# A change to a kernel

A Trainium2 kernel in Tile. Each change is traced through the code before it is run; then its result is given, and at the end why.

## The kernel

This version passes the check below. Parts that the changes do not touch are left out, as marked.

~~~python
import math
from contextlib import ExitStack
import concourse.bass as bass
import concourse.tile as tile
from concourse import bass_isa, mybir
from concourse._compat import with_exitstack
from concourse.masks import make_identity
F32 = mybir.dt.float32
I32 = mybir.dt.int32
AF = mybir.ActivationFunctionType
ALU = mybir.AluOpType
AX = mybir.AxisListType
P = 128
B, T, D = 4, 256, 512
S = 1601
NQ = T // P
NC = D // P
NT = B * NQ
LN_EPS = 1e-5
H0, L0 = 16, 32
LQ = 64
H1, KV, HD = 16, 4, 96
G = H1 // KV
S1 = T + S
R, E = 32, 8
LORA_SCALE = 16.0 / R
GATE_EPS = 1e-6
def splits(n, size):
    return [(a, min(size, n - a)) for a in range(0, n, size)]
@with_exitstack
def xattn_ffn_x2_kernel(
    ctx: ExitStack,
    tc: tile.TileContext,
    x: bass.AP,
    ctxT: bass.AP,
    wq_d: bass.AP,
    w_qk: bass.AP,
    wkv_d: bass.AP,
    wv_u: bass.AP,
    w0qT: bass.AP,
    scaleT: bass.AP,
    zeroT: bass.AP,
    b0: bass.AP,
    wqT: bass.AP,
    wkT: bass.AP,
    wvT: bass.AP,
    woT: bass.AP,
    w1T: bass.AP,
    b1: bass.AP,
    a_lo: bass.AP,
    b_lo: bass.AP,
    limes: bass.AP,
    limesT: bass.AP,
    out: bass.AP,
):
    nc = tc.nc
    const = ctx.enter_context(tc.tile_pool(name="const", bufs=1))
    big = ctx.enter_context(tc.tile_pool(name="big", bufs=1))
    work = ctx.enter_context(tc.tile_pool(name="work", bufs=2))
    small = ctx.enter_context(tc.tile_pool(name="small", bufs=4))
    psum = ctx.enter_context(
        tc.tile_pool(name="psum", bufs=1, space=bass.MemoryType.PSUM)
    )
    def ptile(name):
        return work.tile([P, 512], F32, tag="p", bufs=2, name=name)
# ... lines 66 to 78 stand in the diff
    held = tc.dram_tile([NT * P, D], F32, name="held")
    def load_x(b):
        for q in range(NQ):
            t = b * NQ + q
            xs[t] = work.tile([P, D], F32, tag="x", bufs=2 * NQ, name=f"x_{t}")
            nc.sync.dma_start(out=xs[t], in_=x[t * P : (t + 1) * P, :])
    def load_ctx(b):
        t = big.tile([P, NC, S], F32, tag="ctxT", name=f"ctxT_{b}")
        for c in range(NC):
# ... lines 88 to 100 stand in the diff
    wv_h = const.tile([P, H0, 33], F32, name="wv_h")
    nc.gpsimd.memset(wv_h, 0.0)
    for r in (0, 64):
        nc.sync.dma_start(
            out=wv_h[r : r + L0, :, 0:32], in_=wv_u.rearrange("l (h d) -> l h d", d=32)
        )
        nc.gpsimd.memset(wv_h[r + 32 : r + 33, :, 32:33], 1.0)
    b_rows = const.tile([R + 1, D], F32, name="b_rows")
    b0_sb = const.tile([P, D], F32, name="b0_sb")
# ... lines 110 to 116 stand in the diff
        sb = ptile(f"w0_scale_{c}")
        nc.sync.dma_start(out=sb, in_=scaleT[c : c + 1, :].to_broadcast([P, D]))
        wf = w0T[:, c, :]
        nc.vector.tensor_copy(wf, raw)
        nc.gpsimd.tensor_tensor(wf, wf, zb, ALU.subtract)
        nc.gpsimd.tensor_tensor(wf, wf, sb, ALU.mult)
    def load_weight(src, name):
        n = src.shape[1]
        k = src.shape[0] // P
        t = const.tile([P, k, n], F32, name=name)
        for c in range(k):
            nc.sync.dma_start(out=t[:, c, :], in_=src[c * P : (c + 1) * P, :])
        return t
    wvT_sb = load_weight(wvT, "wvT_sb")
    wkT_sb = load_weight(wkT, "wkT_sb")
    w1T_sb = load_weight(w1T, "w1T_sb")
    a_sb = const.tile([P, NC, R], F32, name="a_sb")
    nc.sync.dma_start(out=a_sb, in_=a_lo.rearrange("(c p) r -> p c r", p=P))
    nc.sync.dma_start(out=b_rows[0:R, :], in_=b_lo)
    nc.sync.dma_start(out=b_rows[R : R + 1, :], in_=b1)
    limesT_sb = const.tile([R, E], F32, name="limesT_sb")
    nc.sync.dma_start(out=limesT_sb, in_=limesT)
    limes_bd = const.tile([B * E, B, R], F32, name="limes_bd")
    nc.gpsimd.memset(limes_bd, 0.0)
    for b in range(B):
        nc.sync.dma_start(out=limes_bd[b * E : (b + 1) * E, b, :], in_=limes)
# ... lines 143 to 158 stand in the diff
                xn,
                xs[b * NQ + q],
                mv[:, q, 0:1],
                rstd[:, q : q + 1],
# ... lines 163 to 365 stand in the diff
                ps[:, : KV * HD],
                lhsT=src[:, c, a : a + P],
                rhs=wvT_sb[:, c, :],
# ... lines 369 to 382 stand in the diff
                ps[:HD, :w],
                lhsT=wkT_sb[:, c, kv * HD : (kv + 1) * HD],
                rhs=src[:, c, a : a + w],
# ... lines 386 to 481 stand in the diff
                ps[:R, :T],
                lhsT=a_sb[:, c, :],
                rhs=xnT[:, c, :],
# ... lines 485 to 491 stand in the diff
                ps[:, :E],
                lhsT=xnT[:, c, 1:T:2],
                rhs=w1T_sb[:, c, :E],
                start=(c == 0),
                stop=False,
# ... lines 497 to 508 stand in the diff
            lhsT=zT[:R, b * T + 1 : (b + 1) * T : 2],
            rhs=limesT_sb,
            start=True,
# ... lines 512 to 544 stand in the diff
    nc.gpsimd.partition_all_reduce(top, peak, P, bass_isa.ReduceOp.max)
    inv = small.tile([P, 2], F32, tag="inv", bufs=1, name="inv")
    nc.vector.tensor_scalar(inv, top, GATE_EPS, None, ALU.max)
    nc.vector.reciprocal(inv, inv)
    nc.vector.tensor_scalar(inv, inv, 0.5, None, ALU.mult)
    def gtile(name):
        return small.tile([P, B, E], F32, tag=name, bufs=1, name=name)
    def gcol(name):
        return small.tile([P, B], F32, tag=name, bufs=1, name=name)
    def wide(col):
        return col[:, :, None].to_broadcast([P, B, E])
    logits = gtile("logits")
    nc.vector.tensor_scalar(logits, gate[:, 0], inv[:, 0:1], None, ALU.mult)
    nc.vector.scalar_tensor_tensor(
        logits, gate[:, 1], inv[:, 1:2], logits, ALU.mult, ALU.add
    )
    lmax = gcol("lmax")
    nc.vector.tensor_reduce(lmax, logits, AX.X, ALU.max)
    nc.vector.tensor_tensor(logits, logits, wide(lmax), ALU.subtract)
    probs = gtile("probs")
    nc.scalar.activation(probs, logits, AF.Exp)
    psums = gcol("psums")
    nc.vector.tensor_reduce(psums, probs, AX.X, ALU.add)
    nc.vector.reciprocal(psums, psums)
    nc.vector.tensor_tensor(probs, probs, wide(psums), ALU.mult)
    ranked = gtile("ranked")
    for b in range(B):
        nc.vector.max(ranked[:, b, :], probs[:, b, :])
    sig = gtile("sig")
    nc.vector.tensor_tensor(
        sig, probs, ranked[:, :, 1:2].to_broadcast([P, B, E]), ALU.subtract
    )
    nc.scalar.activation(sig, sig, AF.Exp, scale=-2.0)
    nc.vector.tensor_scalar(sig, sig, 1.0, None, ALU.add)
    nc.vector.reciprocal(sig, sig)
    nc.vector.tensor_tensor(probs, probs, sig, ALU.mult)
    wsums = gcol("wsums")
    nc.vector.tensor_reduce(wsums, probs, AX.X, ALU.add)
    nc.vector.tensor_scalar(wsums, wsums, 1e-9, None, ALU.add)
    nc.vector.reciprocal(wsums, wsums)
    wts = ptile("wts")
    nc.gpsimd.memset(wts[:, :P], 0.0)
    nc.vector.tensor_tensor(
        wts[:, : B * E].rearrange("p (b e) -> p b e", b=B),
        probs,
        wide(wsums),
        ALU.mult,
    )
    ps = aux_psum("wts_tp")
    nc.tensor.transpose(ps[:, :P], wts[:, :P], ident)
    wtsT = ptile("wtsT")
    nc.vector.tensor_copy(wtsT[: B * E, :P], ps[: B * E, :P])
    mix = aux_psum("mix")
    for b in range(B):
        nc.tensor.matmul(
            mix[:R, b * P : (b + 1) * P],
            lhsT=limes_bd[:, b, :],
            rhs=wtsT[: B * E, :P],
# ... lines 603 to 605 left out
    pairs = zT[:R, :].rearrange("r (a s) -> r a s", s=2)
    nc.vector.scalar_tensor_tensor(
# ... lines 608 to 610 left out
        mix[:R, :, None].to_broadcast([R, B * P, 2]),
        ALU.mult,
        ALU.mult,
    )
    for t in range(NT):
        ps = aux_psum(f"out_ps_{t}")
        nc.tensor.matmul(
            ps,
            lhsT=zT[:, t * P : (t + 1) * P],
            rhs=b_rows[: R + 1, :],
# ... lines 621 to 623 left out
        y = work.tile([P, D], F32, tag="x", bufs=2 * NQ, name=f"y_{t}")
        nc.sync.dma_start(out=y, in_=held[t * P : (t + 1) * P, :])
        nc.vector.tensor_tensor(y, y, ps, ALU.add)
        nc.sync.dma_start(out=out[t * P : (t + 1) * P, :], in_=y)
def kernel(**inputs):
# ... lines 629 to 632 left out
    ins = [
        ("x", a["x"].reshape(B * T, D)),
        ("ctxT", a["ctx_4096"].transpose(0, 2, 1)),
        ("wq_d", a["L0_xattn_Wq_d"]),
        ("w_qk", a["L0_xattn_W_qk"]),
# ... lines 638 to 642 left out
        ("b0", a["L0_ffn_bias"].reshape(1, D)),
        ("wqT", a["L1_xattn_Wq"].T),
        ("wkT", a["L1_xattn_Wk"].T),
        ("wvT", a["L1_xattn_Wv"].T),
        ("woT", a["L1_xattn_Wo"].T),
        ("w1T", a["L1_ffn_W"].T),
        ("b1", a["L1_ffn_b"].reshape(1, D)),
# ... lines 650 to 655 left out
    arrays, args = {}, []
    for name, v in ins:
# ... lines 658 to 660 left out
        args.append(nc.dram_tensor(f"in_{name}", v.shape, dt, kind="ExternalInput").ap())
    args.append(nc.dram_tensor("out_0", (B * T, D), F32, kind="ExternalOutput").ap())
    with tile.TileContext(nc) as tc:
        xattn_ffn_x2_kernel(tc, *args)
    r = run_bass_kernel_spmd(nc, [arrays], core_ids=[0])
    return r.results[0]["out_0"].reshape(B, T, D)
~~~

## The check

Each version is built for the chip and then run in the instruction-level simulator with its race detector on. The run must end, and the outputs must be finite and agree with the reference within bounds. A version can fail by a data race, a semaphore race, a deadlock, NaN or inf, wrong values, a read of memory that it has not written, or a refusal by the build. The simulator fills memory that was never written with NaN and refuses most reads of bytes that still belong to an earlier tile. Tile gives a tile its slot at its first write; tiles of one tag take their slots in the order in which the code first writes them, while other ready work may be reordered; a deadlock over slots is found when the kernel is built.

## Change 1, to the kernel above

~~~diff
--- before.py
+++ after.py
@@ -66,13 +66,13 @@
     def s_psum(name):
         return psum.tile([P, 4, T], F32, tag="s", bufs=2, name=name)
     def o_psum(name):
-        return psum.tile([P, T], F32, tag="o", bufs=2, name=name)
+        return psum.tile([P, T], F32, tag="o", bufs=1, name=name)
+    def m_psum(name):
+        return psum.tile([P, 2, T], F32, tag="m", bufs=1, name=name)
     def aux_psum(name):
         return psum.tile([P, 512], F32, tag="aux", bufs=2, name=name)
     ident = const.tile([P, P], F32, name="ident")
     make_identity(nc, ident)
-    ones = const.tile([P, P], F32, name="ones")
-    nc.gpsimd.memset(ones, 1.0)
     neg_half = const.tile([P, NQ], F32, name="neg_half")
     nc.gpsimd.memset(neg_half, -0.5)
     xs = {}
@@ -88,13 +88,18 @@
             nc.sync.dma_start(out=t[:, c, :], in_=ctxT[b, c * P : (c + 1) * P, :])
         return t
     load_x(0)
-    wq_d_sb = const.tile([P, NC, LQ], F32, name="wq_d_sb")
-    nc.sync.dma_start(out=wq_d_sb, in_=wq_d.rearrange("(c p) n -> p c n", p=P))
-    w_qk_sb = const.tile([LQ, H0, 4, L0], F32, name="w_qk_sb")
+    wq_d_sb = const.tile([P, NC, 2, LQ], F32, name="wq_d_sb")
+    for r in range(2):
+        nc.sync.dma_start(
+            out=wq_d_sb[:, :, r, :], in_=wq_d.rearrange("(c p) n -> p c n", p=P)
+        )
+    w_qk_sb = const.tile([P, H0 // 2, 4, L0], F32, name="w_qk_sb")
     for r in range(4):
-        nc.sync.dma_start(
-            out=w_qk_sb[:, :, r, :], in_=w_qk.rearrange("q (h l) -> q h l", l=L0)
-        )
+        for k in range(2):
+            nc.sync.dma_start(
+                out=w_qk_sb[k * LQ : (k + 1) * LQ, :, r, :],
+                in_=w_qk.rearrange("q (k h l) -> k q h l", k=2, l=L0)[k],
+            )
     wkv_d_sb = const.tile([P, NC, L0], F32, name="wkv_d_sb")
     nc.sync.dma_start(out=wkv_d_sb, in_=wkv_d.rearrange("(c p) n -> p c n", p=P))
     first_ctx = load_ctx(0)
@@ -110,7 +115,7 @@
     nc.sync.dma_start(out=b0_sb, in_=b0.to_broadcast([P, D]))
     w0T = const.tile([P, NC, D], F32, name="w0T")
     for c in range(NC):
-        raw = work.tile([P, 512], I32, tag="S", bufs=7, name=f"w0_raw_{c}")
+        raw = work.tile([P, 512], I32, tag="S", bufs=8, name=f"w0_raw_{c}")
         nc.sync.dma_start(out=raw, in_=w0qT[c * P : (c + 1) * P, :])
         zb = ptile(f"w0_zero_{c}")
         nc.sync.dma_start(out=zb, in_=zeroT[c : c + 1, :].to_broadcast([P, D]))
@@ -143,16 +148,16 @@
     zT = const.tile([R + 1, B * T], F32, name="zT")
     nc.gpsimd.memset(zT[R : R + 1, :], 1.0)
     gate = const.tile([P, 2, B, E], F32, name="gate")
-    def layernorm_T(b, name):
-        xnT = work.tile([P, NC, T], F32, tag="xnT", bufs=2, name=f"xnT_{name}")
-        mv = small.tile([P, NQ, 2], F32, tag="mv", name=f"mv_{name}")
+    def ln_normal(b, name):
+        mv = small.tile([P, NQ, 2], F32, tag="mv", bufs=2, name=f"mv_{name}")
         for q in range(NQ):
-            st = small.tile([P, 6], F32, tag="st", name=f"st_{name}_{q}")
+            st = small.tile([P, 6], F32, tag="st", bufs=2, name=f"st_{name}_{q}")
             nc.vector.bn_stats(st, xs[b * NQ + q])
             nc.vector.bn_aggr(mv[:, q, :], st)
-        rstd = small.tile([P, NQ], F32, tag="rstd", name=f"rstd_{name}")
+        rstd = small.tile([P, NQ], F32, tag="rstd", bufs=2, name=f"rstd_{name}")
         nc.vector.tensor_scalar(rstd, mv[:, :, 1], LN_EPS, None, ALU.add)
         nc.gpsimd.tensor_tensor(rstd, rstd, neg_half, ALU.pow)
+        xns = []
         for q in range(NQ):
             xn = ptile(f"xn_{name}_{q}")
             nc.vector.tensor_scalar(
@@ -163,203 +168,138 @@
                 ALU.subtract,
                 ALU.mult,
             )
+            xns.append(xn)
+        return xns
+    def ln_transposed(name, xns):
+        xnT = work.tile([P, NC, T], F32, tag="xnT", bufs=2, name=f"xnT_{name}")
+        for q in range(NQ):
             tp = aux_psum(f"xn_tp_{name}_{q}")
             for c in range(NC):
                 nc.tensor.transpose(
-                    tp[:, c * P : (c + 1) * P], xn[:, c * P : (c + 1) * P], ident
+                    tp[:, c * P : (c + 1) * P], xns[q][:, c * P : (c + 1) * P], ident
                 )
-            nc.any.tensor_copy(
-                xnT[:, :, q * P : (q + 1) * P],
-                tp.rearrange("p (c t) -> p c t", c=NC),
-            )
+            dst = xnT[:, :, q * P : (q + 1) * P]
+            src = tp.rearrange("p (c t) -> p c t", c=NC)
+            if q == 0:
+                nc.scalar.copy(dst, src)
+            else:
+                nc.vector.tensor_copy(dst, src)
         return xnT
-    def softmax_T(name, groups, scores, scale):
-        tiles = []
-        mx = work.tile([P, 2, T], F32, tag="mx", bufs=2, name=f"mx_{name}")
-        for g, n in enumerate(groups):
-            ps = scores(g)
-            st = work.tile([P, 4, T], F32, tag="S", bufs=7, name=f"S_{name}_{g}")
-            nc.scalar.copy(st[:, :n, :], ps)
-            if g == 0:
-                nc.vector.tensor_tensor(mx, st[:, 0:2, :], st[:, 2:4, :], ALU.max)
-            else:
-                for a, w in splits(n, 2):
-                    nc.vector.tensor_tensor(
-                        mx[:, :w, :], mx[:, :w, :], st[:, a : a + w, :], ALU.max
-                    )
-            tiles.append(st)
-        nc.vector.tensor_tensor(mx[:, 0, :], mx[:, 0, :], mx[:, 1, :], ALU.max)
-        tp = aux_psum(f"mxT_{name}")
-        for q in range(NQ):
-            nc.tensor.transpose(
-                tp[:, q * P : (q + 1) * P], mx[:, 0, q * P : (q + 1) * P], ident
-            )
-        m = small.tile([P, NQ], F32, tag="m", name=f"m_{name}")
-        nc.vector.tensor_reduce(
-            m, tp[:, :T].rearrange("p (q k) -> p q k", q=NQ), AX.X, ALU.max
-        )
-        tp = aux_psum(f"mB_ps_{name}")
-        for q in range(NQ):
-            nc.tensor.transpose(
-                tp[:, q * P : (q + 1) * P], m[:, q : q + 1].to_broadcast([P, P]), ident
-            )
-        mb = work.tile([P, T], F32, tag="mB", bufs=2, name=f"mB_{name}")
-        nc.vector.tensor_copy(mb, tp[:, :T])
-        for st, n in zip(tiles, groups):
-            nc.vector.tensor_tensor(
-                st[:, :n, :],
-                st[:, :n, :],
-                mb[:, None, :].to_broadcast([P, n, T]),
-                ALU.subtract,
-            )
-            nc.scalar.activation(st[:, :n, :], st[:, :n, :], AF.Exp, scale=scale)
-        return tiles
     FULL = S // P
     DUP = (FULL + 1) * P - S
     ctx_at = [t * P for t in range(FULL)] + [S - P]
     NK0 = FULL + 1
-    def l0_latents(b, cT):
+    NK1 = NK0 + NQ
+    VW = HD + 1
+    key_at = ctx_at + [S + q * P for q in range(NQ)]
+    ORDER0 = [[0, 4, 1, 5], [2, 6, 3, 7], [8, 12, 9], [10, 11]]
+    GROUPS0 = [len(o) for o in ORDER0]
+    GROUPS1 = [4, 4, 4, 3]
+    st8 = [dict() for _ in range(B)]
+    def l0_latents(b):
+        cT = st8[b]["cT"]
         ps = aux_psum(f"ckv_ps_{b}")
+        for s in range(4):
+            for c in range(NC):
+                for r in range(4):
+                    t = 4 * s + r
+                    if t < NK0:
+                        nc.tensor.matmul(
+                            ps[r * L0 : (r + 1) * L0, s * P : (s + 1) * P],
+                            lhsT=wkv_d_sb[:, c, :],
+                            rhs=cT[:, c, ctx_at[t] : ctx_at[t] + P],
+                            start=(c == 0),
+                            stop=(c == NC - 1),
+                        )
         ckvT = work.tile([P, 4, P], F32, tag="ckvT", bufs=1, name=f"ckvT_{b}")
-        for r in range(4):
-            for s in range(4):
-                t = 4 * s + r
-                if t >= NK0:
-                    continue
-                for c in range(NC):
-                    nc.tensor.matmul(
-                        ps[r * L0 : (r + 1) * L0, s * P : (s + 1) * P],
-                        lhsT=wkv_d_sb[:, c, :],
-                        rhs=cT[:, c, ctx_at[t] : ctx_at[t] + P],
-                        start=(c == 0),
-                        stop=(c == NC - 1),
-                    )
         flat = ckvT.rearrange("p s k -> p (s k)")
         nc.gpsimd.memset(ckvT[:, 3, :], 0.0)
-        nc.any.tensor_copy(flat[:, : 3 * P], ps[:, : 3 * P])
-        nc.any.tensor_copy(flat[0:L0, 3 * P :], ps[0:L0, 3 * P :])
+        nc.scalar.copy(flat[:, : 3 * P], ps[:, : 3 * P])
+        nc.scalar.copy(flat[0:L0, 3 * P :], ps[0:L0, 3 * P :])
+        st8[b]["ckvT"] = ckvT
+    def l0_latents_T(b):
+        ckvT = st8[b]["ckvT"]
         ps = aux_psum(f"ckv_tp_{b}")
         for s in range(4):
             nc.tensor.transpose(ps[:, s * P : (s + 1) * P], ckvT[:, s, :], ident)
         ckv = work.tile([P, 16, 2, L0], F32, tag="ckv", bufs=1, name=f"ckv_{b}")
         nc.gpsimd.memset(ckv[:, :, 1, :], 1.0)
-        nc.any.tensor_copy(ckv[:, :, 0, :], ps.rearrange("p (t l) -> p t l", l=L0))
+        nc.scalar.copy(ckv[:, :, 0, :], ps.rearrange("p (t l) -> p t l", l=L0))
         nc.gpsimd.memset(ckv[0:DUP, FULL, :, :], 0.0)
-        return ckvT, ckv
-    def l0_attention(b, ckvT, ckv):
-        xnT = layernorm_T(b, f"a0_{b}")
+        st8[b]["ckv"] = ckv
+    def l0_query_latent(b):
+        xnT = ln_transposed(f"a0_{b}", st8[b]["xn"])
         ps = aux_psum(f"cq_ps_{b}")
         for c in range(NC):
             nc.tensor.matmul(
-                ps[:LQ, :T],
-                lhsT=wq_d_sb[:, c, :],
+                ps[:, :T],
+                lhsT=wq_d_sb[:, c, :, :].rearrange("p r n -> p (r n)"),
                 rhs=xnT[:, c, :],
                 start=(c == 0),
                 stop=(c == NC - 1),
             )
-        cqT = work.tile([LQ, T], F32, tag="cqT", bufs=1, name=f"cqT_{b}")
-        nc.any.tensor_copy(cqT, ps[:LQ, :T])
-        order = [[0, 4, 1, 5], [2, 6, 3, 7], [8, 12, 9], [10, 11]]
-        groups = [len(o) for o in order]
-        for hg in range(4):
-            qr = work.tile([P, 4, T], F32, tag="q", bufs=2, name=f"q0_{b}_{hg}")
-            for i in range(2):
-                ps = aux_psum(f"q0_ps_{b}_{hg}_{i}")
-                for j in range(2):
-                    h = hg * 4 + i * 2 + j
-                    nc.tensor.matmul(
-                        ps[:, j * T : (j + 1) * T],
-                        lhsT=w_qk_sb[:, h, :, :].rearrange("q r l -> q (r l)"),
-                        rhs=cqT,
-                        start=True,
-                        stop=True,
-                    )
-                nc.any.tensor_copy(
-                    qr[:, 2 * i : 2 * i + 2, :].rearrange("p j t -> p (j t)"), ps
-                )
-            oTs = []
-            for j in range(4):
-                h = hg * 4 + j
-                pss = {}
-                def scores(g):
-                    if g % 2 == 0:
-                        for e in (g, g + 1):
-                            pss[e] = s_psum(f"s0_{b}_{h}_{e}")
-                        for s in (2 * (g // 2), 2 * (g // 2) + 1):
-                            for r in range(4):
-                                t = 4 * s + r
-                                if t >= NK0:
-                                    continue
-                                e = g + r // 2
-                                rows = slice(r * L0, (r + 1) * L0)
-                                nc.tensor.matmul(
-                                    pss[e][:, 2 * (r % 2) + s % 2, :],
-                                    lhsT=ckvT[rows, s, :],
-                                    rhs=qr[rows, j, :],
-                                    start=True,
-                                    stop=True,
-                                )
-                    ps = pss[g]
-                    return ps[:, 0:4:2, :] if g == 3 else ps[:, : groups[g], :]
-                tiles = softmax_T(f"0_{b}_{h}", groups, scores, 1.0 / math.sqrt(L0))
-                po = o_psum(f"o0_{b}_{h}")
-                for par in range(2):
-                    run = [(e, i) for e in range(4) for i in range(groups[e])]
-                    run = [(e, i) for e, i in run if order[e][i] % 2 == par]
-                    for k, (e, i) in enumerate(run):
-                        nc.tensor.matmul(
-                            po[64 * par : 64 * par + 64, :],
-                            lhsT=ckv[:, order[e][i], :, :].rearrange("p o l -> p (o l)"),
-                            rhs=tiles[e][:, i, :],
-                            start=(k == 0),
-                            stop=(k == len(run) - 1),
-                        )
-                oT = work.tile([P, T], F32, tag="oT0", bufs=4, name=f"oT0_{b}_{h}")
-                nc.any.tensor_copy(oT, po)
-                oTs.append(oT)
-            for q in range(NQ):
-                ps = aux_psum(f"vu_ps_{b}_{hg}_{q}")
-                for j in range(4):
-                    nc.tensor.matmul(
-                        ps[:, j * 33 : (j + 1) * 33],
-                        lhsT=oTs[j][:, q * P : (q + 1) * P],
-                        rhs=wv_h[:, hg * 4 + j, :],
-                        start=True,
-                        stop=True,
-                    )
-                ov = ps[:, : 4 * 33].rearrange("p (h d) -> p h d", h=4)
-                den = small.tile([P, 4], F32, tag="den", name=f"den_{b}_{hg}_{q}")
-                nc.vector.reciprocal(den, ov[:, :, 32])
-                o = small.tile([P, 4, 32], F32, tag="o0", bufs=1, name=f"o0n_{b}_{hg}_{q}")
-                nc.vector.tensor_tensor(
-                    o, ov[:, :, 0:32], den[:, :, None].to_broadcast([P, 4, 32]), ALU.mult
-                )
-                xt = xs[b * NQ + q][:, hg * P : (hg + 1) * P]
-                nc.gpsimd.tensor_tensor(
-                    xt, xt, o.rearrange("p h d -> p (h d)"), ALU.add
-                )
-    def l0_ffn(b):
-        xnT = layernorm_T(b, f"f0_{b}")
+        cqT = work.tile([P, T], F32, tag="cqT", bufs=1, name=f"cqT_{b}")
+        nc.scalar.copy(cqT, ps[:, :T])
+        st8[b]["cqT"] = cqT
+    def l0_query(b, hg, i):
+        if i == 0:
+            st8[b]["q0", hg] = work.tile(
+                [P, 4, T], F32, tag="q", bufs=2, name=f"q0_{b}_{hg}"
+            )
+        qr = st8[b]["q0", hg]
+        ps = aux_psum(f"q0_ps_{b}_{hg}_{i}")
+        for j in range(2):
+            h = hg * 4 + i * 2 + j
+            rows = slice(h // 8 * LQ, (h // 8 + 1) * LQ)
+            nc.tensor.matmul(
+                ps[:, j * T : (j + 1) * T],
+                lhsT=w_qk_sb[rows, h % 8, :, :].rearrange("q r l -> q (r l)"),
+                rhs=st8[b]["cqT"][rows, :],
+                start=True,
+                stop=True,
+            )
+        nc.scalar.copy(qr[:, 2 * i : 2 * i + 2, :].rearrange("p j t -> p (j t)"), ps)
+    def l0_output(b, hg, q):
+        ps = aux_psum(f"vu_ps_{b}_{hg}_{q}")
+        for j in range(4):
+            nc.tensor.matmul(
+                ps[:, j * 33 : (j + 1) * 33],
+                lhsT=st8[b]["oT0", hg * 4 + j][:, q * P : (q + 1) * P],
+                rhs=wv_h[:, hg * 4 + j, :],
+                start=True,
+                stop=True,
+            )
+        ov = ps[:, : 4 * 33].rearrange("p (h d) -> p h d", h=4)
+        den = small.tile([P, 4], F32, tag="den", bufs=2, name=f"den_{b}_{hg}_{q}")
+        nc.vector.reciprocal(den, ov[:, :, 32])
+        o = small.tile([P, 4, 32], F32, tag="o0", bufs=2, name=f"o0n_{b}_{hg}_{q}")
+        nc.vector.tensor_tensor(
+            o, ov[:, :, 0:32], den[:, :, None].to_broadcast([P, 4, 32]), ALU.mult
+        )
+        xt = xs[b * NQ + q][:, hg * P : (hg + 1) * P]
+        nc.gpsimd.tensor_tensor(xt, xt, o.rearrange("p h d -> p (h d)"), ALU.add)
+    def l0_bias(b):
         for q in range(NQ):
             xt = xs[b * NQ + q]
             nc.gpsimd.tensor_tensor(xt, xt, b0_sb, ALU.add)
-            ps = aux_psum(f"f0_ps_{b}_{q}")
-            for c in range(NC):
-                nc.tensor.matmul(
-                    ps,
-                    lhsT=xnT[:, c, q * P : (q + 1) * P],
-                    rhs=w0T[:, c, :],
-                    start=(c == 0),
-                    stop=(c == NC - 1),
-                )
-            nc.vector.tensor_tensor(xt, xt, ps, ALU.add)
-    NK1 = NK0 + NQ
-    VW = HD + 1
-    def new_v(b):
+    def linear(b, q, xnT, w, name):
+        ps = aux_psum(f"{name}_{b}_{q}")
+        for c in range(NC):
+            nc.tensor.matmul(
+                ps,
+                lhsT=xnT[:, c, q * P : (q + 1) * P],
+                rhs=w[:, c, :],
+                start=(c == 0),
+                stop=(c == NC - 1),
+            )
+        xt = xs[b * NQ + q]
+        nc.vector.tensor_tensor(xt, xt, ps, ALU.add)
+    def new_values(b):
         v = work.tile([P, NK1, KV, VW], F32, tag="v", bufs=1, name=f"v_{b}")
         nc.gpsimd.memset(v[:, :, :, HD:VW], 1.0)
-        return v
-    def values(b, v, t, src, a):
+        st8[b]["v"] = v
+    def values(b, t, src, a):
+        v = st8[b]["v"]
         ps = aux_psum(f"v_ps_{b}_{t}")
         for c in range(NC):
             nc.tensor.matmul(
@@ -369,14 +309,18 @@
                 start=(c == 0),
                 stop=(c == NC - 1),
             )
-        nc.any.tensor_copy(
+        nc.scalar.copy(
             v[:, t, :, 0:HD], ps[:, : KV * HD].rearrange("p (k d) -> p k d", k=KV)
         )
         if t == FULL:
             nc.gpsimd.memset(v[0:DUP, t, :, :], 0.0)
-    def new_keys(b, kv):
-        return work.tile([HD, S1], F32, tag="kT", bufs=2, name=f"kT_{b}_{kv}")
-    def keys(b, kv, kT, src, a, w, at):
+    def ctx_values(b, t):
+        values(b, t, st8[b]["cT"], ctx_at[t])
+    def keys(b, kv, src, a, w, at):
+        if at == 0:
+            st8[b]["kT", kv] = work.tile(
+                [HD, S1], F32, tag="kT", bufs=2, name=f"kT_{b}_{kv}"
+            )
         ps = aux_psum(f"k_ps_{b}_{kv}_{at}")
         for c in range(NC):
             nc.tensor.matmul(
@@ -386,96 +330,72 @@
                 start=(c == 0),
                 stop=(c == NC - 1),
             )
-        nc.any.tensor_copy(kT[:, at : at + w], ps[:HD, :w])
-    def ctx_keys(b, kv, cT):
-        kT = new_keys(b, kv)
-        for a, w in splits(S, 512):
-            keys(b, kv, kT, cT, a, w, a)
-        return kT
-    def l1_attention(b, cT, v, kTs):
-        xnT = layernorm_T(b, f"a1_{b}")
-        for q in range(NQ):
-            values(b, v, NK0 + q, xnT, q * P)
-        key_at = ctx_at + [S + q * P for q in range(NQ)]
-        groups = [4, 4, 4, 3]
-        for kv in range(KV):
-            wq = work.tile([P, NC, G * HD], F32, tag="wq", bufs=1, name=f"wq_{b}_{kv}")
-            nc.sync.dma_start(
-                out=wq,
-                in_=wqT.rearrange("(c p) n -> p c n", p=P)[
-                    :, :, kv * G * HD : (kv + 1) * G * HD
-                ],
-            )
-            wo = work.tile([HD, G, D], F32, tag="wo", bufs=1, name=f"wo_{b}_{kv}")
-            nc.sync.dma_start(
-                out=wo,
-                in_=woT[kv * G * HD : (kv + 1) * G * HD, :].rearrange(
-                    "(g d) n -> d g n", d=HD
-                ),
-            )
-            kT = kTs[kv] if kv < len(kTs) else ctx_keys(b, kv, cT)
-            keys(b, kv, kT, xnT, 0, T, S)
-            qT = work.tile([HD, G, T], F32, tag="q", bufs=2, name=f"q1_{b}_{kv}")
-            for i in range(G // 2):
-                ps = aux_psum(f"q1_ps_{b}_{kv}_{i}")
-                for j in range(2):
-                    g = 2 * i + j
-                    for c in range(NC):
-                        nc.tensor.matmul(
-                            ps[:HD, j * T : (j + 1) * T],
-                            lhsT=wq[:, c, g * HD : (g + 1) * HD],
-                            rhs=xnT[:, c, :],
-                            start=(c == 0),
-                            stop=(c == NC - 1),
-                        )
-                nc.any.tensor_copy(
-                    qT[:, 2 * i : 2 * i + 2, :].rearrange("p j t -> p (j t)"),
-                    ps[:HD, :],
+        nc.scalar.copy(st8[b]["kT", kv][:, at : at + w], ps[:HD, :w])
+    def ctx_keys(b, kv, a, w):
+        keys(b, kv, st8[b]["cT"], a, w, a)
+    def load_wq(b, kv):
+        wq = work.tile([P, NC, G * HD], F32, tag="wq", bufs=1, name=f"wq_{b}_{kv}")
+        nc.sync.dma_start(
+            out=wq,
+            in_=wqT.rearrange("(c p) n -> p c n", p=P)[
+                :, :, kv * G * HD : (kv + 1) * G * HD
+            ],
+        )
+        st8[b]["wq"] = wq
+    def load_wo(b, kv):
+        wo = work.tile([HD, G, D], F32, tag="wo", bufs=1, name=f"wo_{b}_{kv}")
+        nc.sync.dma_start(
+            out=wo,
+            in_=woT[kv * G * HD : (kv + 1) * G * HD, :].rearrange(
+                "(g d) n -> d g n", d=HD
+            ),
+        )
+        st8[b]["wo"] = wo
+    def l1_query(b, kv, i):
+        if i == 0:
+            st8[b]["q1", kv] = work.tile(
+                [HD, G, T], F32, tag="q", bufs=2, name=f"q1_{b}_{kv}"
+            )
+        qT = st8[b]["q1", kv]
+        ps = aux_psum(f"q1_ps_{b}_{kv}_{i}")
+        for j in range(2):
+            g = 2 * i + j
+            for c in range(NC):
+                nc.tensor.matmul(
+                    ps[:HD, j * T : (j + 1) * T],
+                    lhsT=st8[b]["wq"][:, c, g * HD : (g + 1) * HD],
+                    rhs=st8[b]["xnT1"][:, c, :],
+                    start=(c == 0),
+                    stop=(c == NC - 1),
                 )
-            oT = work.tile([HD, G, T], F32, tag="oT1", bufs=1, name=f"oT1_{b}_{kv}")
-            for g in range(G):
-                name = f"1_{b}_{kv}_{g}"
-                def scores(e):
-                    ps = s_psum(f"s{name}_{e}")
-                    for i in range(groups[e]):
-                        a = key_at[4 * e + i]
-                        nc.tensor.matmul(
-                            ps[:, i, :],
-                            lhsT=kT[:, a : a + P],
-                            rhs=qT[:, g, :],
-                            start=True,
-                            stop=True,
-                        )
-                    return ps[:, : groups[e], :]
-                tiles = softmax_T(name, groups, scores, 1.0 / math.sqrt(HD))
-                po = o_psum(f"o{name}")
-                for t in range(NK1):
-                    nc.tensor.matmul(
-                        po[:VW, :],
-                        lhsT=v[:, t, kv, :],
-                        rhs=tiles[t // 4][:, t % 4, :],
-                        start=(t == 0),
-                        stop=(t == NK1 - 1),
-                    )
-                rr = small.tile([P, T], F32, tag="rr", bufs=1, name=f"rr{name}")
-                nc.vector.reciprocal(rr[HD:VW, :], po[HD:VW, :])
-                rb = small.tile([HD, T], F32, tag="rb", bufs=1, name=f"rb{name}")
-                nc.gpsimd.partition_broadcast(rb, rr[HD:VW, :], HD)
-                nc.vector.tensor_tensor(oT[:, g, :], po[:HD, :], rb, ALU.mult)
-            for q in range(NQ):
-                ps = aux_psum(f"wo_ps_{b}_{kv}_{q}")
-                for g in range(G):
-                    nc.tensor.matmul(
-                        ps,
-                        lhsT=oT[:, g, q * P : (q + 1) * P],
-                        rhs=wo[:, g, :],
-                        start=(g == 0),
-                        stop=(g == G - 1),
-                    )
-                xt = xs[b * NQ + q]
-                nc.vector.tensor_tensor(xt, xt, ps, ALU.add)
-    def l1_ffn(b):
-        xnT = layernorm_T(b, f"f1_{b}")
+        nc.scalar.copy(
+            qT[:, 2 * i : 2 * i + 2, :].rearrange("p j t -> p (j t)"), ps[:HD, :]
+        )
+        if i == 1 and kv + 1 < KV:
+            load_wq(b, kv + 1)
+    def l1_normalise(b, kv):
+        oT, sums = st8[b]["oT1", kv], st8[b]["sums", kv]
+        nc.vector.reciprocal(sums, sums)
+        for g in range(G):
+            rb = small.tile([HD, T], F32, tag="rb", bufs=1, name=f"rb_{b}_{kv}_{g}")
+            nc.gpsimd.partition_broadcast(rb, sums[32 * g : 32 * g + 1, :], HD)
+            nc.gpsimd.tensor_tensor(oT[:, g, :], oT[:, g, :], rb, ALU.mult)
+    def l1_output(b, kv, q):
+        ps = aux_psum(f"wo_ps_{b}_{kv}_{q}")
+        for g in range(G):
+            nc.tensor.matmul(
+                ps,
+                lhsT=st8[b]["oT1", kv][:, g, q * P : (q + 1) * P],
+                rhs=st8[b]["wo"][:, g, :],
+                start=(g == 0),
+                stop=(g == G - 1),
+            )
+        xt = xs[b * NQ + q]
+        nc.vector.tensor_tensor(xt, xt, ps, ALU.add)
+        if q == 1 and kv + 1 < KV:
+            load_wo(b, kv + 1)
+    def l1_gate(b):
+        xnT = st8[b]["xnTf"]
         ps = aux_psum(f"z_ps_{b}")
         for c in range(NC):
             nc.tensor.matmul(
@@ -485,7 +405,7 @@
                 start=(c == 0),
                 stop=(c == NC - 1),
             )
-        nc.any.tensor_copy(zT[:R, b * T : (b + 1) * T], ps[:R, :T])
+        nc.scalar.copy(zT[:R, b * T : (b + 1) * T], ps[:R, :T])
         ps = aux_psum(f"g_ps_{b}")
         for c in range(NC):
             nc.tensor.matmul(
@@ -497,12 +417,13 @@
             )
         nc.tensor.matmul(
             ps[:, :E],
-            lhsT=ones[R : R + 1, :],
+            lhsT=zT[R : R + 1, 0:P],
             rhs=b_rows[R : R + 1, :E],
             start=False,
             stop=True,
         )
         nc.vector.tensor_copy(gate[:, 0, b, :], ps[:, :E])
+    def l1_gate_delta(b):
         ps = aux_psum(f"d_ps_{b}")
         nc.tensor.matmul(
             ps[:, :E],
@@ -512,33 +433,308 @@
             stop=True,
         )
         nc.vector.tensor_copy(gate[:, 1, b, :], ps[:, :E])
-        for q in range(NQ):
-            ps = aux_psum(f"f1_ps_{b}_{q}")
-            for c in range(NC):
+    def hold(b):
+        for t in range(b * NQ, (b + 1) * NQ):
+            nc.sync.dma_start(out=held[t * P : (t + 1) * P, :], in_=xs[t])
+    class Head:
+        def copy(self, g, ps):
+            n = self.groups[g]
+            t = work.tile([P, 4, T], F32, tag="S", bufs=8, name=f"S{self.name}_{g}")
+            nc.scalar.copy(t[:, :n, :], ps)
+            self.tiles.append(t)
+        def maxima(self, g):
+            n, t = self.groups[g], self.tiles[g]
+            if g == 0:
+                self.mx = work.tile([P, 2, T], F32, tag="mx", bufs=2, name=f"mx{self.name}")
+                nc.vector.tensor_tensor(self.mx, t[:, 0:2, :], t[:, 2:4, :], ALU.max)
+                return
+            for a, w in splits(n, 2):
+                nc.vector.tensor_tensor(
+                    self.mx[:, :w, :], self.mx[:, :w, :], t[:, a : a + w, :], ALU.max
+                )
+        def last_maximum(self):
+            mx = self.mx
+            nc.vector.tensor_tensor(mx[:, 0, :], mx[:, 0, :], mx[:, 1, :], ALU.max)
+        def max_over_keys(self):
+            self.mp = m_psum(f"m_ps{self.name}")
+            for q in range(NQ):
+                nc.tensor.transpose(
+                    self.mp[:, 0, q * P : (q + 1) * P],
+                    self.mx[:, 0, q * P : (q + 1) * P],
+                    ident,
+                )
+            self.m = small.tile([P, NQ], F32, tag="m", bufs=2, name=f"m{self.name}")
+            nc.vector.tensor_reduce(
+                self.m,
+                self.mp[:, 0, :].rearrange("p (q k) -> p q k", q=NQ),
+                AX.X,
+                ALU.max,
+            )
+        def spread_max(self):
+            for q in range(NQ):
+                nc.tensor.transpose(
+                    self.mp[:, 1, q * P : (q + 1) * P],
+                    self.m[:, q : q + 1].to_broadcast([P, P]),
+                    ident,
+                )
+            self.mb = work.tile([P, T], F32, tag="mB", bufs=2, name=f"mB{self.name}")
+            nc.vector.tensor_copy(self.mb, self.mp[:, 1, :])
+        def subtract(self, g):
+            n, t = self.groups[g], self.tiles[g]
+            nc.vector.tensor_tensor(
+                t[:, :n, :],
+                t[:, :n, :],
+                self.mb[:, None, :].to_broadcast([P, n, T]),
+                ALU.subtract,
+            )
+        def weights(self, g):
+            n, t = self.groups[g], self.tiles[g]
+            nc.scalar.activation(t[:, :n, :], t[:, :n, :], AF.Exp, scale=self.scale)
+    class Head0(Head):
+        layer, groups, scale = 0, GROUPS0, 1.0 / math.sqrt(L0)
+        steps = [[0, 1], [2, 3]]
+        def __init__(self, b, h):
+            self.b, self.h, self.name, self.tiles = b, h, f"0_{b}_{h}", []
+        def scores(self, step):
+            pss = [s_psum(f"s{self.name}_{g}") for g in self.steps[step]]
+            qr = st8[self.b]["q0", self.h // 4]
+            for s in (2 * step, 2 * step + 1):
+                for r in range(4):
+                    if 4 * s + r < NK0:
+                        rows = slice(r * L0, (r + 1) * L0)
+                        nc.tensor.matmul(
+                            pss[r // 2][:, 2 * (r % 2) + s % 2, :],
+                            lhsT=st8[self.b]["ckvT"][rows, s, :],
+                            rhs=qr[rows, self.h % 4, :],
+                            start=True,
+                            stop=True,
+                        )
+            for g, ps in zip(self.steps[step], pss):
+                self.copy(g, ps[:, 0:4:2, :] if g == 3 else ps[:, : self.groups[g], :])
+        def product(self):
+            po = o_psum(f"o{self.name}")
+            run = [(t, g, i) for g, o in enumerate(ORDER0) for i, t in enumerate(o)]
+            halves = [[r for r in run if r[0] % 2 == par] for par in range(2)]
+            for k in range(len(halves[0])):
+                for par in range(2):
+                    if k < len(halves[par]):
+                        t, g, i = halves[par][k]
+                        nc.tensor.matmul(
+                            po[64 * par : 64 * par + 64, :],
+                            lhsT=st8[self.b]["ckv"][:, t, :, :].rearrange("p o l -> p (o l)"),
+                            rhs=self.tiles[g][:, i, :],
+                            start=(k == 0),
+                            stop=(k == len(halves[par]) - 1),
+                        )
+            oT = work.tile([P, T], F32, tag="oT0", bufs=4, name=f"oT0{self.name}")
+            nc.scalar.copy(oT, po)
+            st8[self.b]["oT0", self.h] = oT
+    class Head1(Head):
+        layer, groups, scale = 1, GROUPS1, 1.0 / math.sqrt(HD)
+        steps = [[0], [1], [2], [3]]
+        def __init__(self, b, h):
+            self.b, self.h, self.name, self.tiles = b, h, f"1_{b}_{h}", []
+            self.kv, self.g = h // G, h % G
+        def scores(self, step):
+            ps = s_psum(f"s{self.name}_{step}")
+            for i in range(self.groups[step]):
+                a = key_at[4 * step + i]
                 nc.tensor.matmul(
-                    ps,
-                    lhsT=xnT[:, c, q * P : (q + 1) * P],
-                    rhs=w1T_sb[:, c, :],
-                    start=(c == 0),
-                    stop=(c == NC - 1),
+                    ps[:, i, :],
+                    lhsT=st8[self.b]["kT", self.kv][:, a : a + P],
+                    rhs=st8[self.b]["q1", self.kv][:, self.g, :],
+                    start=True,
+                    stop=True,
                 )
-            xt = xs[b * NQ + q]
-            nc.vector.tensor_tensor(xt, xt, ps, ALU.add)
-    for b in range(B):
+            self.copy(step, ps[:, : self.groups[step], :])
+        def product(self):
+            b, kv, g = self.b, self.kv, self.g
+            if g == 0:
+                st8[b]["oT1", kv] = work.tile(
+                    [HD, G, T], F32, tag="oT1", bufs=1, name=f"oT1_{b}_{kv}"
+                )
+                sums = work.tile([P, T], F32, tag="sums", bufs=1, name=f"sums_{b}_{kv}")
+                nc.gpsimd.memset(sums, 1.0)
+                st8[b]["sums", kv] = sums
+            po = o_psum(f"o{self.name}")
+            for t in range(NK1):
+                nc.tensor.matmul(
+                    po[:VW, :],
+                    lhsT=st8[b]["v"][:, t, kv, :],
+                    rhs=self.tiles[t // 4][:, t % 4, :],
+                    start=(t == 0),
+                    stop=(t == NK1 - 1),
+                )
+            nc.scalar.copy(st8[b]["oT1", kv][:, g, :], po[:HD, :])
+            nc.scalar.copy(st8[b]["sums", kv][32 * g : 32 * g + 1, :], po[HD:VW, :])
+    queue = []
+    now = [0]
+    def later(us, first, last, what, *args):
+        queue.append((us, first, last, what, args))
+    def fill(us):
+        k = 0
+        while k < len(queue):
+            cost, first, last, what, args = queue[k]
+            if last <= now[0] or (us > 0 and first <= now[0]):
+                us -= cost
+                queue.pop(k)
+                what(*args)
+            else:
+                k += 1
+    def slot(cur, nxt, before, after):
+        ready = []
+        def more(n):
+            while nxt is not None and len(ready) < n and nxt.steps_done < len(nxt.steps):
+                nxt.scores(nxt.steps_done)
+                ready.extend(nxt.steps[nxt.steps_done])
+                nxt.steps_done += 1
+        more(2)
+        cur.maxima(3)
+        cur.last_maximum()
+        cur.max_over_keys()
+        if nxt is not None:
+            nxt.maxima(0)
+        if cur.layer == 1:
+            more(3)
+        cur.spread_max()
+        cur.subtract(0)
+        cur.weights(0)
+        if nxt is None or nxt.layer == 1:
+            more(4)
+            fill(before)
+        else:
+            fill(before)
+            more(4)
+        cur.subtract(1)
+        cur.weights(1)
+        if nxt is not None:
+            nxt.maxima(1)
+        cur.subtract(2)
+        cur.weights(2)
+        cur.subtract(3)
+        cur.weights(3)
+        if nxt is not None:
+            nxt.maxima(2)
+        cur.product()
+        fill(after)
+        now[0] += 1
+    Head.steps_done = 0
+    def first_scores(head):
+        while head.steps_done < len(head.steps):
+            head.scores(head.steps_done)
+            head.steps_done += 1
+        for g in range(3):
+            head.maxima(g)
+    def load(b):
         if b:
             load_x(b)
-        cT = load_ctx(b) if b else first_ctx
-        ckvT, ckv = l0_latents(b, cT)
-        l0_attention(b, ckvT, ckv)
-        v = new_v(b)
-        for t in range(NK0):
-            values(b, v, t, cT, ctx_at[t])
-        kTs = [ctx_keys(b, kv, cT) for kv in range(2)]
-        l0_ffn(b)
-        l1_attention(b, cT, v, kTs)
-        l1_ffn(b)
-        for t in range(b * NQ, (b + 1) * NQ):
-            nc.sync.dma_start(out=held[t * P : (t + 1) * P, :], in_=xs[t])
+        st8[b]["cT"] = load_ctx(b) if b else first_ctx
+    def l0_norm(b):
+        st8[b]["xn"] = ln_normal(b, f"a0_{b}")
+    def f1_norm(b):
+        st8[b]["xnf"] = ln_normal(b, f"f1_{b}")
+    def f1_norm_T(b):
+        st8[b]["xnTf"] = ln_transposed(f"f1_{b}", st8[b]["xnf"])
+    def f1_linear(b, q):
+        linear(b, q, st8[b]["xnTf"], w1T_sb, "f1")
+        if q == NQ - 1:
+            hold(b)
+    def queue_start(b, s):
+        later(0.1, s - 4, s - 4, l0_norm, b)
+        later(2.0, s - 3, s - 3, l0_latents, b)
+        later(0.5, s - 3, s - 3, l0_latents_T, b)
+        later(2.5, s - 3, s - 3, l0_query_latent, b)
+        for i in range(2):
+            later(0.9, s - 2, s - 2, l0_query, b, 0, i)
+    for_k = splits(S, 512)
+    engines = {getattr(mybir.EngineType, e) for e in ("PE", "Activation", "DVE", "Pool")}
+    with tc.manual_schedule(engines=engines):
+        load(0)
+        queue_start(0, 0)
+        fill(0)
+        first_scores_of = Head0(0, 0)
+        first_scores(first_scores_of)
+        heads = [Head0(0, h) for h in range(H0)]
+        heads[0] = first_scores_of
+        for b in range(B):
+            s0 = now[0]
+            new_values(b)
+            load_wq(b, 0)
+            load_wo(b, 0)
+            for hg in range(1, 4):
+                for i in range(2):
+                    later(0.9, s0 + 4 * hg - 3 + i, s0 + 4 * hg - 2, l0_query, b, hg, i)
+            for hg in range(4):
+                for q in range(NQ):
+                    s = s0 + 4 * hg + 4
+                    later(0.9, s, s + q if hg < 3 else 10**9, l0_output, b, hg, q)
+            for a, w in for_k:
+                later(4 * w / 600, s0, s0 + H0, ctx_keys, b, 0, a, w)
+            for t in range(NK0):
+                later(2.6, s0, s0 + 10**6, ctx_values, b, t)
+            for a, w in for_k:
+                later(4 * w / 600, s0, s0 + 10**6, ctx_keys, b, 1, a, w)
+            for h in range(H0):
+                slot(heads[h], heads[h + 1] if h + 1 < H0 else None, 2.2, 0)
+            for q in range(NQ):
+                l0_output(b, 3, q)
+            queue[:] = [e for e in queue if e[3] is not l0_output]
+            l0_bias(b)
+            fill(5)
+            xns = ln_normal(b, f"f0_{b}")
+            fill(6)
+            xnT = ln_transposed(f"f0_{b}", xns)
+            fill(2)
+            for q in range(NQ):
+                linear(b, q, xnT, w0T, "f0")
+            fill(2)
+            xns = ln_normal(b, f"a1_{b}")
+            fill(9)
+            st8[b]["xnT1"] = xnT1 = ln_transposed(f"a1_{b}", xns)
+            fill(2)
+            for i in range(2):
+                l1_query(b, 0, i)
+            keys(b, 0, xnT1, 0, T, S)
+            heads = [Head1(b, h) for h in range(H1)]
+            for q in range(NQ):
+                values(b, NK0 + q, xnT1, q * P)
+            for e in [e for e in queue if e[3] in (ctx_values, ctx_keys)]:
+                queue.remove(e)
+                e[3](*e[4])
+            first_scores(heads[0])
+            s0 = now[0]
+            for kv in range(1, KV):
+                s = s0 + 4 * kv
+                later(1.8, s - 4, s - 2, keys, b, kv, xnT1, 0, T, S) if kv == 1 else None
+                for i in range(2):
+                    later(3.5, s - 4, s - 2, l1_query, b, kv, i)
+                if kv + 1 < KV:
+                    for a, w in for_k:
+                        later(4 * w / 600, s, s + 2, ctx_keys, b, kv + 1, a, w)
+                    later(1.8, s, s + 2, keys, b, kv + 1, xnT1, 0, T, S)
+            for kv in range(KV):
+                s = s0 + 4 * kv + 4
+                later(0.1, s, s, l1_normalise, b, kv)
+                for q in range(NQ):
+                    later(3.5, s + 1, s + 2, l1_output, b, kv, q)
+            s = s0 + H1
+            if b + 1 < B:
+                later(0.0, s - 6, s - 6, load, b + 1)
+                queue_start(b + 1, s)
+            later(0.1, s + 2, s + 3, f1_norm, b)
+            later(1.0, s + 3, s + 4, f1_norm_T, b)
+            later(2.5, s + 4, s + 5, l1_gate, b)
+            later(0.3, s + 5, s + 6, l1_gate_delta, b)
+            for q in range(NQ):
+                later(3.5, s + 5, s + 6, f1_linear, b, q)
+            following = [Head0(b + 1, h) for h in range(H0)] if b + 1 < B else []
+            line = heads + following
+            for h in range(H1):
+                slot(line[h], line[h + 1] if h + 1 < len(line) else None, 4.5, 0)
+            heads = following
+        while queue:
+            fill(10)
+            now[0] += 1
     peak = small.tile([P, 2], F32, tag="peak", bufs=1, name="peak")
     nc.vector.tensor_reduce(peak, gate, AX.XY, ALU.max, apply_absolute_value=True)
     top = small.tile([P, 2], F32, tag="top", bufs=1, name="top")
~~~

### Trace

**Step 1. The hunks in order.**
- Hunk 1: `o` goes to bufs=1, a new PSUM tag `m` appears, and `ones` is removed.
- Hunk 2: `wq_d_sb` is doubled, and `w_qk_sb` is folded into two 64-partition halves.
- Hunk 3: tag `S` goes from 7 to 8 bufs.
- Hunk 4: the layernorm is split into `ln_normal` and `ln_transposed`, `softmax_T` is removed, and `l0_latents` has new loops. L0/L1 bodies become small functions keyed by `st8`.
- Hunk 5: values, keys, queries, `l1_normalise` and `l1_output`, with tiles `kT`, `wq`, `wo`, `q` and `sums`.
- Hunk 6: the bias row is read from `zT[R : R + 1, 0:P]`.
- Hunk 7: `Head0`/`Head1`, `queue`, `fill`, `slot`, and a driver inside `tc.manual_schedule(engines=engines)` over PE, Activation, DVE and Pool.

**Step 2. PSUM banks.** Tag `s` is 4*256*4 = 4 KiB, two banks, times 2 = 4 banks. `o` takes 1, `m` takes 1 (2 KiB) and `aux` takes 2. The sum is 8, which fills PSUM exactly.

**Step 3. Folded weights.** `"q (k h l) -> k q h l"` with k=2 and l=32 gives [64, 8, 32] per k, matching `w_qk_sb[k * LQ : (k + 1) * LQ, :, r, :]`. Head 0 reads rows 0:64 index 0, head 8 reads rows 64:128 index 0, and head 15 reads index 7. `cqT` has both halves because `wq_d_sb[:, c, :, :]` gives 128 columns, both copies DMA-written. Operands share their start partition.

**Step 4. Accumulation groups.** In `l0_latents` the c loop encloses r, so four groups are open at once. They sit in partitions 32r..32r+31 of one bank. The Trainium skill's PSUM page states that groups in different quadrants of one bank are independent. For s=0 all four finish before s=1 issues a start. `Head0.product` interleaves partitions 0:64 and 64:128, again disjoint quadrants. The even half has 7 members and the odd half 6, covered by `if k < len(halves[par])`.

**Step 5. Row tiles in Head0.scores.** r=0 writes bank 0 of the first tile, r=1 its bank 1, r=2 and r=3 the two banks of the second. Each row tile has its own bank. For step 1, t=12 lands at index 1 of group 2, as `[8, 12, 9]` wants.

**Step 6. The bias row.** `zT[R : R + 1, :]` is set to 1.0 by `nc.gpsimd.memset` at partition 32, the same partition as `b_rows[R : R + 1, :E]`. `l1_gate` writes only `zT[:R, ...]`. The ones are there.

**Step 7. Space.** Sizes rounded up to 32 bytes:
- const 47488; ctxT 25632, running 73120.
- p 4096, x 8192, S 32768, mx 4096, mB 2048: 124320.
- ckvT 2048, ckv 4096, cqT 1024, q 8192, oT0 4096: 143776.
- v 23296, kT 14912, wq 6144, wo 8192: 196320.
- oT1 4096, sums 1024, xnT 8192: 209632.
- small 3072: 212704.

The limit of about 208 KiB is about 212,800, so about 100 bytes remain. It fits narrowly on that figure.

**Step 8. Rotation of S, q and kT.** Two live heads use 8 `S` tiles, the bufs count. q1(b,2) is written from slot s0+4, and q1(b,0)'s last reader, head 3's scores, is issued in slot s0+2. kT(b,2) starts at s0+4, likewise after the readers of kT(b,0). These rotate safely.

**Step 9. Does `oT1` (bufs=1) rotate safely?** Take b=0 in the L1 loop, where slot number s0+h has `cur` = head h. For kv=0, `s = s0 + 4 * kv + 4` = s0+4. `later(0.1, s, s, l1_normalise, b, kv)` runs at s0+4. `later(3.5, s + 1, s + 2, l1_output, b, kv, q)` has first = s0+5.

At slot s0+4, `fill(before)` cannot take `l1_output`: `first <= now[0]` is 5 <= 4, false, and `last` is s0+6. Then `cur.product()` for head 4 has g = 0, so it makes a new `oT1` tile for kv=1. Its first write is `nc.scalar.copy(st8[b]["oT1", kv][:, g, :], po[:HD, :])` on ACT. The only slot is held by oT1(0,0), whose readers in `l1_output(0, 0, q)` have not been issued. ACT therefore waits for PE matmuls of slot s0+5 or later. `fill(after)` has us = 0 and takes only items with last <= s0+4, so not these.

**Step 10. Can PE reach those matmuls while ACT waits?** Slot s0+5 has cur = head 5 and nxt = head 6.
- `more(2)`: scores steps 0 and 1 take both `s` tiles. Head 5's copies were on ACT before the stalled one, so both tiles are free. Each step's `nc.scalar.copy` into `S` is queued on ACT behind the stalled `oT1` copy.
- `max_over_keys` can proceed on PE, because head 5's tiles were copied earlier.
- `if cur.layer == 1: more(3)`: step 2 needs a third `s_psum` with bufs=2. It must wait for the copy of step 0, which is behind the stalled ACT instruction.
- `fill(before)`, where `l1_output` could be issued at the earliest, comes after this on PE.

The cycle: ACT's oT1(0,1) copy waits on PE `l1_output(0,0)`; PE waits at head 6's step 2 scores on an ACT copy behind that same `oT1` copy. The skill gives ACT strict FIFO and PE matmuls in program order. `manual_schedule` names both engines, which on its printed face keeps their code order.

**Step 11. Does another tile break it?** `sums` (bufs=1) closes: `l1_normalise` runs in slot s before the product's memset. `wo` is loaded by DMA on sync, which may wait without blocking PE. Neither frees `oT1`.

**Step 12. `oT0` in a later batch.** For b=1, at s0+4 `l1_gate` spends the 2.2 budget, so `l0_output(1,0,1)` slips to s0+5. Head 4's `oT0` copy (bufs=4) then precedes its release, and in s0+5 three `aux` tiles are wanted ahead of blocked DVE copies. That is a second slot cycle, later than step 10's.

**Step 13. Weighing.** Arithmetic, indices and banks hold where traced; space is a narrow residual risk. The `oT1` cycle arises from the fixed `first` and `last` slots in the first batch's L1 phase and does not depend on timing. The forecast is a slot deadlock, expected already when the kernel is built.

Verdict before the run: it deadlocks (chance of passing: 5 in 100).

### Result

The version deadlocked.

~~~text
DeadlockException: Deadlock detected!
Tile wo_0_1_2313 (needed by I-2314, InstDMACopy from kernel.py::347) is waiting for a slot of tag 'wo' of pool 'work' (bufs=1); all of that tag's slots are held by wo_0_0_325.
Tile ctxT_1_2685 (needed by I-2686, InstDMACopy from kernel.py::88) is waiting for a slot of tag 'ctxT' of pool 'big' (bufs=1); all of that tag's slots are held by ctxT_0_98.
Tile x_4_5652 (needed by I-5653, InstDMACopy from kernel.py::84) is waiting for a slot of tag 'x' of pool 'work' (bufs=4); all of that tag's slots are held by x_0_80, x_1_82, x_2_2681, x_3_2683.
Tile wq_0_3_2299 (needed by I-2300, InstDMACopy from kernel.py::338) is waiting for a slot of tag 'wq' of pool 'work' (bufs=1); all of that tag's slots are held by wq_0_2_1874.
Tile oT1_0_1_2125 (needed by I-2144, InstTensorCopy from kernel.py::568) is waiting for a slot of tag 'oT1' of pool 'work' (bufs=1); all of that tag's slots are held by oT1_0_0_1800.
Tile s1_0_6_2_2170 (needed by I-2171, InstMatmult from kernel.py::542) is waiting for a slot of tag 's' of pool 'psum' (bufs=2); all of that tag's slots are held by s1_0_6_0_2146, s1_0_6_1_2153.
If the tiles on a line above must be live at the same time, raise bufs= for their tag or give some of them another tag.
  line 859, in kernel: with tile.TileContext(nc) as tc:
~~~

## Trying a fix

Steps 9 and 10 found this: `oT1_0_1` waits on `oT1_0_0` (`bufs=1`), and `s1_0_6_2` waits on `s1_0_6_0` and `s1_0_6_1`; `wo_0_1` awaits the same outputs. Step 12 names the `oT0` twin. Both outputs must precede the product; Step 7 leaves no room for another buffer.

~~~diff
--- before.py
+++ after.py
@@ -668,5 +668,5 @@
                 for q in range(NQ):
                     s = s0 + 4 * hg + 4
-                    later(0.9, s, s + q if hg < 3 else 10**9, l0_output, b, hg, q)
+                    later(0.9, s, s if hg < 3 else 10**9, l0_output, b, hg, q)
             for a, w in for_k:
                 later(4 * w / 600, s0, s0 + H0, ctx_keys, b, 0, a, w)
@@ -717,5 +717,5 @@
                 later(0.1, s, s, l1_normalise, b, kv)
                 for q in range(NQ):
-                    later(3.5, s + 1, s + 2, l1_output, b, kv, q)
+                    later(3.5, s, s, l1_output, b, kv, q)
             s = s0 + H1
             if b + 1 < B:
~~~

With `last` equal to `s`, `fill(before)` issues both outputs in slot `s` whatever the budget, after `l1_normalise` and before `cur.product()` wants the slot. No tile grows, so about 100 bytes stay free. The forced cost pushes context keys and values back, but the leftover loop still issues them. Recounting `q`, `kT`, `xnT`, `p` and `S` shows each release before its reuse. The narrow space total and numeric faults that the deadlock hid remain the risk. Chance of passing: 84 in 100.

The patched version gave wrong values.

~~~text
output 0 (4, 256, 512): relative error 4.496e-01 (under 2e-2 is asked for); farthest at (0, 33, 314): -1.5317825078964233 for -7.3734331130981445
~~~

### A second try, on top of the first

The first fault is gone: the build ends without a deadlock, and a fault that it hid now shows. The message gives relative error 4.496e-01 against 2e-2 and, at (0, 33, 314), -1.5317825078964233 for -7.3734331130981445. Before the change, `l0_ffn` took `layernorm_T` of `xs` first and only then added `b0_sb` to the residual. The new driver calls `l0_bias(b)` ahead of `ln_normal(b, f"f0_{b}")`, so mean, variance and `xn` come from `xs` plus the bias, and a wrong input reaches `w0T` and all of layer 1. A repair has to normalise the unbiased residual and still add the bias once before the `a1` norm. Moving the call directly behind `ln_normal` restores that order. Folded weights, head order, key offsets, `sums`, gate and the other norms recount as equal to the original.

~~~diff
--- before.py
+++ after.py
@@ -680,7 +680,7 @@
                 l0_output(b, 3, q)
             queue[:] = [e for e in queue if e[3] is not l0_output]
-            l0_bias(b)
             fill(5)
             xns = ln_normal(b, f"f0_{b}")
+            l0_bias(b)
             fill(6)
             xnT = ln_transposed(f"f0_{b}", xns)
~~~

`ln_normal` now reads `xs` before Pool adds `b0_sb`, and `linear` still adds the product afterwards, as in the original. The Pool additions wait for earlier Vector reads, which depend on nothing issued later, so no cycle arises. No tile or slot changes, and the space total stays the same. The risk is a second numeric slip: the message shows a large error, and the size of the bias is not printed. Chance of passing: 86 in 100.

The patched version passed the check.

The last run confirms that moving `l0_bias(b)` behind the norm restores the values; that hunk ran alone on top of the first two. The need for the `oT0` hunk is not proven. The patch cures the faults; it was not run on a chip. It gives up the later slots for outputs. "Both outputs must precede the product" is too strong: a second `oT1` buffer, after freeing space, is another mend.

## Why change 1 failed

For the deadlock the rule is that, on engines kept in code order, the last reader of a tile has to be issued before the first write of the tile that reuses its slot, or at least without needing, directly or through other engines, that write or anything queued behind it on the engine that waits there. With `bufs=1`, as for `oT1`, that is the tag's next tile. It comes from `manual_schedule`, which names PE and Activation, and from Tile's slots; the message bears it out. The old `l1_attention` was protected because each `kv` pass read its `oT` in the output matmuls before the next pass made one.

The second rule is that a residual update may move only across code that does not read the residual, other additions to it apart. `bn_stats` and the normalising `tensor_scalar` read `xs`, so a bias added first changes what the norm returns. Tile orders these accesses as the code writes them and cannot restore the intended order. The old `l0_ffn` was protected by calling `layernorm_T` before its bias loop.

On a chip. The build stops while the instructions are being ordered, so no program exists and nothing reaches a chip.

The trace in hindsight. Steps 9 and 10 decided the forecast, naming both the `oT1` slot and head 6's third `s` tile, as the message does. Step 1 counts seven hunks, but the diff prints ten, so its numbers from hunk 4 on do not match: the removal of `softmax_T` stands in the fifth, the bias row in the ninth and the head classes with the driver in the tenth. The forecast does not rest on that numbering.

Step 7 recounts: the const tiles printed in the code and the diff sum to 47488, and the total is 212704. The margin of about 100 bytes is less than the 4096 that a second `oT1` buffer takes, so on that figure such a repair would first have to free space. The patched version grows no tile.

Step 12 named a second cycle, over `oT0`. The patched version forces both outputs out in slot s there too, but no run had that cycle alone, so it rests on the code.

The trace did not name the place of `l0_bias(b)`. Step 13 limits its statement on arithmetic to what was traced, and the order of the bias and the norm lay outside that. The deadlock hid this fault, since the build ended before any value was computed.

To carry over. When a hand-ordered software pipeline defers the reader of a tile, count the tag's buffers and find the tile that reuses its slot. If that tile's first write comes before the deferred reader in the code, check that the reader's engine can reach the reader without anything that the stalled engine still owes it. When a function is split into pieces, check also that each in-place update still stands on the same side of every read of that tile.
